# A change to a kernel

A Trainium2 kernel in raw Bass. Each change is traced through the code before it is run; then its result is given, and at the end why.

## The inputs

From the reference program:

~~~python
kernel_name = 'mk_conv_seq_d1_conv_nhwc64_3f3014'
_drawn_inputs = setup_inputs
def setup_inputs(seed: int = 0):
    np.random.seed(seed)
    _w = jnp.asarray
    def _rec_inputs():
        import jax
        import jax.numpy as jnp
        _gk = jax.random.key(seed)
        x = -8.161e-05 + 0.9999 * jax.random.normal(jax.random.fold_in(_gk, 1), (8, 512, 207, 64), jnp.float32)
        return x
    x = _rec_inputs()
    def _L0_conv_setup():
        import jax, jax.numpy as jnp
        import numpy as np
        from jax import lax
        _DEC_LO = np.array([-0.010597401784997278, 0.032883011666982945, 0.030841381835986965, -0.18703481171888114, -0.02798376941698385, 0.6308807679295904, 0.7148465705525415, 0.23037781330885523], dtype=np.float32)
        _DEC_HI = np.array([-0.23037781330885523, 0.7148465705525415, -0.6308807679295904, -0.02798376941698385, 0.18703481171888114, 0.030841381835986965, -0.032883011666982945, -0.010597401784997278], dtype=np.float32)
        _L = 8
        _LEVEL = 3
        _ANA_K = jnp.asarray(np.stack([_DEC_LO[::-1].copy(), _DEC_HI[::-1].copy()]))[:, None, :]
        _SYN_K = jnp.asarray(np.stack([_DEC_LO, _DEC_HI]))[None, :, :]
        def _dwt(sig):
            out = lax.conv_general_dilated(sig[:, None, :], _ANA_K, (2,), [(_L - 2, _L - 1)], dimension_numbers=('NCH', 'OIH', 'NCH'))
            return (out[:, 0], out[:, 1])
        def _idwt(ca, cd):
            lhs = jnp.stack([ca, cd], axis=1)
            out = lax.conv_general_dilated(lhs, _SYN_K, (1,), [(1, 1)], lhs_dilation=(2,), dimension_numbers=('NCH', 'OIH', 'NCH'))
            return out[:, 0]
        key = jax.random.key(seed)
        ks = jax.random.split(key, 4)
        B, T, N, D = (8, 512, 207, 64)
        x = jax.random.normal(ks[0], (B, T, N, D), dtype=jnp.float32)
        component_weights = jax.random.normal(ks[1], (_LEVEL + 1, 1, 1, D, 1), dtype=jnp.float32) * 0.2
        proj_w = jax.random.normal(ks[2], (D, D), dtype=jnp.float32) * (1.0 / np.sqrt(D).astype(np.float32))
        proj_b = jax.random.normal(ks[3], (D,), dtype=jnp.float32) * 0.01
        return {'x': x, 'component_weights': component_weights, 'proj_w': proj_w, 'proj_b': proj_b}
    _L0_conv_all = _L0_conv_setup()
    _L0_conv_in = {k: v for k, v in _L0_conv_all.items() if k in ('component_weights', 'proj_w', 'proj_b', )}
    del _L0_conv_all
    return {
        "x": x,
        "L0_conv_component_weights": _L0_conv_in["component_weights"],
        "L0_conv_proj_w": _L0_conv_in["proj_w"],
        "L0_conv_proj_b": _L0_conv_in["proj_b"],
    }
def setup_inputs(seed=0):
    import zlib
    import numpy as np
    out = dict(_drawn_inputs(seed))
    spreads = {}
    factors = {'L0_conv_proj_b': 4.73}
    for name, (base, spread) in spreads.items():
        noise = np.random.default_rng([zlib.crc32(name.encode()), seed]).standard_normal(out[name].shape)
        drawn = base * np.exp(spread * noise) if base else spread * noise
        out[name] = jnp.asarray(drawn.astype(out[name].dtype))
    for name, factor in factors.items():
        out[name] = (out[name] * factor).astype(out[name].dtype)
    return out
~~~

## The kernel

This version passes the check below. Parts that the changes do not touch are left out, as marked.

~~~python
import concourse.bass as bass
from concourse import mybir
from contextlib import ExitStack
import itertools
import numpy as np
BATCH, TIME, NODES, CHANNELS = 8, 512, 207, 64
LEVELS = 3
COMPONENTS = LEVELS + 1
PERIOD = 2 ** LEVELS
WINDOW = 128
WINDOWS = TIME // WINDOW
HALF = WINDOW // 2
STEP = HALF // PERIOD
CORE = [STEP, STEP, 2 * STEP, 4 * STEP]
HALO = [6, 6, 5, 3]
HALO_COLS = sum(HALO)
HALF_COLS = HALF + HALO_COLS
QUAD = 32
PART_WINDOWS = 2
PARTS = WINDOWS // PART_WINDOWS
PART_COLS = PART_WINDOWS * WINDOW + HALO_COLS
SEAM = PART_WINDOWS * WINDOW
TAIL_AT = PART_COLS + SEAM
PAIR_COLS = TAIL_AT + QUAD
PAIR = 2 * CHANNELS
PAIRS = 4
GROUP = PAIRS * PAIR
NODE_COLS = GROUP // 2
ORDER = [2, 3, 0, 1]
PLACE = [ORDER.index(w) for w in range(WINDOWS)]
UNITS = [(2, 3), (0, 1)]
LATE, EARLY = 0, 1
HIGH_AT, AGAIN_AT, LOW_AT, BIAS_AT = 0, HALO_COLS, 2 * HALO_COLS, 3 * HALO_COLS
BIAS_PARTS = 3
SLOTS = 4
SLOT_NODES = 18
SLOT_PAIRS = SLOT_NODES // 2
SLOT = SLOT_NODES * CHANNELS
SLOTS_ALL = BATCH * NODES // SLOT_NODES
TURNS = SLOTS_ALL // SLOTS
GROUPS = SLOTS * SLOT_PAIRS // PAIRS
COEF_SETS = 3
SETS = 3
TURN_USES = GROUPS // SETS
LOOP_SLOT = 144
DEC_LO = np.array([-0.010597401784997278, 0.032883011666982945, 0.030841381835986965, -0.18703481171888114,
                   -0.02798376941698385, 0.6308807679295904, 0.7148465705525415, 0.23037781330885523], np.float32)
DEC_HI = np.array([-0.23037781330885523, 0.7148465705525415, -0.6308807679295904, -0.02798376941698385,
# ... lines 49 to 68 left out
    cols = []
# ... lines 70 to 102 left out
    first = 0
# ... lines 104 to 109 left out
def wavelet_mix(nc, x, comp_w, w_t, bias, analysis_m, synthesis_m, edge_m, out):
    fp32 = mybir.dt.float32
    fp32r = mybir.dt.float32r
    ALU = mybir.AluOpType
    ACT = mybir.ActivationFunctionType
    ENG = mybir.EngineType
    def by_window(ap):
        return ap.rearrange("b (w p) n d -> b p w (n d)", p=WINDOW)
    x_view, out_view = by_window(x), by_window(out)
    with ExitStack() as ctx:
        def sb(name, shape, dtype=fp32):
            return ctx.enter_context(nc.sbuf_tensor(name, shape, dtype))
        def pb(name, shape):
            return ctx.enter_context(nc.psum_tensor(name, shape, fp32))
        def sem(name):
            return ctx.enter_context(nc.semaphore(name))
# ... lines 126 to 141 left out
        coefs_sb = sb("coefs_sb", [PAIR, COEF_SETS * PAIRS, PAIR_COLS])
        proj_hi = [[sb(f"proj_hi{w}_{i}", [WINDOW, GROUP], fp32r) for i in range(SETS)] for w in range(WINDOWS)]
        proj_lo = [[sb(f"proj_lo{w}_{i}", [WINDOW, GROUP], fp32r) for i in range(SETS)] for w in range(WINDOWS)]
        tail_sb = sb("tail_sb", [QUAD, GROUP])
        tail_lo = [sb(f"tail_lo{i}", [QUAD, GROUP], fp32r) for i in range(SETS)]
        stack_sb = sb("stack_sb", [2 * HALF, 2 * SETS, GROUP], fp32r)
        coefs_ps = pb("coefs_ps", [PAIR, PARTS, 512])
# ... lines 149 to 167 left out
        stored = [sem(f"stored{s}") for s in range(SLOTS)]
        half_analysed = sem("half_analysed")
        analysed = sem("analysed")
        scaled = sem("scaled")
        seamed = sem("seamed")
        projected = sem("projected")
        hi_copied = sem("hi_copied")
        lo_copied = sem("lo_copied")
        turned = sem("turned")
        tail_hi_copied = sem("tail_hi_copied")
        tail_lo_copied = sem("tail_lo_copied")
        edge_moved = {w: sem(f"edge_moved{w}") for w in (1, 2, 3)}
        edges_sent = [[sem(f"edges_sent{u}_{i}") for i in range(SETS)] for u in range(2)]
        half_synthesised = sem("half_synthesised")
        synthesised = sem("synthesised")
        summed = sem("summed")
        SLOT_DMAS = 2
        WARM_UP = 8
        LAST_NODES = PAIRS * 2
        FIRST_NODES = [0, 4, 10, SLOT_NODES]
        EDGE_SENDS = 4 * 16
        STACK_DMAS = 2 * BIAS_PARTS
        half_rows = [slice(0, HALF), slice(HALF, 2 * HALF)]
        node_rows = [slice(0, CHANNELS), slice(CHANNELS, 2 * CHANNELS)]
        def coefs_of(g, p):
            return coefs_sb[:, (g % COEF_SETS) * PAIRS + p, :]
        def own_cols(w):
            at = (w // PART_WINDOWS) * PART_COLS + (w % PART_WINDOWS) * WINDOW
            return slice(at, at + WINDOW)
        first_banks = [[coefs_ps[:, 0, :], coefs_ps[:, 1, :]], [proj_ps[0][:, 0, :], proj_ps[0][:, 1, :]],
                       [proj_ps[1][:, 0, :], proj_ps[1][:, 1, :]], [synth_ps[0][:, :], synth_ps[1][:, :]]]
        def proj_of(w):
            return proj_ps[PLACE[w] % 2]
        def stack_of(g, u):
            return stack_sb[:, u * SETS + g % SETS, :]
        def build_scale(engine, part):
# ... lines 204 to 213 left out
        def _(sp):
            def slot_views(k, view, first=0, last=SLOT_NODES):
                s = k % SLOTS
                node = k * SLOT_NODES + first
                end = k * SLOT_NODES + last
                parts = []
                while node < end:
                    b, n = node // NODES, node % NODES
                    count = min(end - node, NODES - n)
                    at = s * SLOT + (node - k * SLOT_NODES) * CHANNELS
                    parts.append((view[b, :, :, n * CHANNELS:(n + count) * CHANNELS],
                                  x_sb[:, :, at:at + count * CHANNELS]))
                    node += count
                return parts
            def halves(parts):
                if len(parts) == SLOT_DMAS:
                    return parts
                (dram, slot), = parts
                return [(dram[:, 0:2, :], slot[:, 0:2, :]), (dram[:, 2:4, :], slot[:, 2:4, :])]
            def load_slot(k):
                for dram, slot in halves(slot_views(k, x_view)):
                    sp.dma_start(slot, dram).then_inc(loaded[k % SLOTS], 16)
            def store_slot(k):
                for dram, slot in halves(slot_views(k, out_view)):
                    sp.dma_start(dram, slot).then_inc(stored[k % SLOTS], 16)
            for i in range(3):
                (dram, slot), = slot_views(0, x_view, FIRST_NODES[i], FIRST_NODES[i + 1])
                sp.dma_start(slot, dram).then_inc(first_loaded[i], 16)
            sp.wait_ge(consts_loaded, 16 * 2)
            load_slot(1)
            sp.wait_ge(rest_built, 2)
            sp.wait_ge(bias_split, 2)
            sp.wait_ge(stacks_cleared, 2)
            for half in range(2):
                for part in range(BIAS_PARTS):
                    row = half * HALF + BIAS_AT + part
                    each = bias_parts[:, part, :].bitcast(fp32).unsqueeze(1).to_broadcast([1, 2 * SETS, GROUP])
                    sp.dma_start(stack_sb[row:row + 1, :, :].bitcast(fp32), each).then_inc(stacks_set, 16)
            for k in range(2, SLOTS - 1):
                load_slot(k)
            for k in range(SLOTS_ALL):
                turn, s = k // SLOTS, k % SLOTS
                groups = turn * GROUPS + -(-(s + 1) * SLOT_PAIRS // PAIRS)
                ahead = k + SLOTS - 1
                if ahead < SLOTS_ALL:
                    if k > 0:
                        before = k - 1
                        sp.wait_ge(stored[before % SLOTS], (before // SLOTS + 1) * 16 * SLOT_DMAS)
                    load_slot(ahead)
                if k == SLOTS_ALL - 1:
                    break
                sp.wait_ge(summed, groups * WINDOWS)
                store_slot(k)
            last_k, groups = SLOTS_ALL - 1, TURNS * GROUPS
            (dram, slot), = slot_views(last_k, out_view, 0, SLOT_NODES - LAST_NODES)
            sp.wait_ge(summed, (groups - 1) * WINDOWS)
            sp.dma_start(dram, slot).then_inc(stored[SLOTS - 1], 16)
            (dram, slot), = slot_views(last_k, out_view, SLOT_NODES - LAST_NODES, SLOT_NODES)
            for done, first in ((2, 2), (4, 0)):
                sp.wait_ge(summed, (groups - 1) * WINDOWS + done)
                sp.dma_start(dram[:, first:first + 2, :], slot[:, first:first + 2, :]).then_inc(stored[SLOTS - 1], 16)
            for s in range(SLOTS - 1):
                sp.wait_ge(stored[s], TURNS * 16 * SLOT_DMAS)
            sp.wait_ge(stored[SLOTS - 1], (TURNS - 1) * 16 * SLOT_DMAS + 16 * 3)
        @block.gpsimd
        def _(pool):
            nc.gpsimd.memset(stack_sb[:, EARLY * SETS:(EARLY + 1) * SETS, :].bitcast(fp32), 0.0).then_inc(stacks_cleared, 1)
            pool.wait_ge(comp_loaded, 2 * 16)
            build_scale(nc.gpsimd, 0).then_inc(scale_built, 1)
            def add_seam(turn, g, p):
                done = (turn * GROUPS + g) * PAIRS + p
                coefs = coefs_of(g, p)
                halo, own = coefs[:, SEAM:SEAM + HALO_COLS], coefs[:, PART_COLS:PART_COLS + HALO_COLS]
                pool.wait_ge(scaled, done + 1)
                nc.gpsimd.tensor_tensor(own, halo, own, ALU.add).then_inc(seamed, 1)
            def split_tail(turn, g):
                pool.wait_ge(tail_hi_copied, turn * GROUPS + g + 1)
                nc.gpsimd.tensor_tensor(tail_lo[g % SETS][0:HALO_COLS, :], tail_sb[0:HALO_COLS, :],
                                        stack_of(g, LATE)[0:HALO_COLS, :].bitcast(fp32),
                                        ALU.subtract).then_inc(tail_lo_copied, 1)
            def await_edge(turn, g, w):
                pool.wait_ge(hi_copied, (turn * GROUPS + g) * WINDOWS + (PLACE[w] + 1))
                pool.wait_ge(lo_copied, (turn * GROUPS + g) * WINDOWS + (PLACE[w] + 1))
            def await_tail(turn, g):
                pool.wait_ge(tail_lo_copied, turn * GROUPS + g + 1)
            def send_edge(g, u, half, high, low):
                sent = edges_sent[u][g % SETS]
                for at, source in ((AGAIN_AT, high), (LOW_AT, low)):
                    rows = slice(half * HALF + at, half * HALF + at + HALO_COLS)
                    pool.dma_start(stack_of(g, u)[rows, :].bitcast(fp32),
                                   source[0:HALO_COLS, :].bitcast(fp32)).then_inc(sent, 16)
            def send_window(g, w, u, half):
                send_edge(g, u, half, proj_hi[w][g % SETS], proj_lo[w][g % SETS])
            def send_tail(g):
                send_edge(g, LATE, 0, stack_of(g, LATE), tail_lo[g % SETS])
            def turn_of(turn, first=False, last=False):
                for g in range(GROUPS):
                    def seam_ahead(p):
                        if g + 1 < GROUPS:
                            add_seam(turn, g + 1, p)
                        elif not last:
                            add_seam(turn + 1, 0, p)
                    behind = (turn, g - 1) if g > 0 else (turn - 1, GROUPS - 1)
                    if not (first and g == 0):
                        await_edge(*behind, 1)
                    seam_ahead(0)
                    if not (first and g == 0):
                        send_window(behind[1], 1, EARLY, 1)
                    await_edge(turn, g, 3)
                    seam_ahead(1)
                    send_window(g, 2, EARLY, 0)
                    send_window(g, 3, LATE, 1)
                    split_tail(turn, g)
                    await_tail(turn, g)
                    seam_ahead(2)
                    send_tail(g)
                    seam_ahead(3)
            for p in range(PAIRS):
                add_seam(0, 0, p)
            turn_of(0, first=True)
            with nc.Fori(1, TURNS - 1, engines=(ENG.Pool,), hint_back_edge=True) as turn:
                turn_of(turn)
            turn_of(TURNS - 1, last=True)
            await_edge(TURNS - 1, GROUPS - 1, 1)
            send_window(GROUPS - 1, 1, EARLY, 1)
        @block.tensor
        def _(pe):
            pe.wait_ge(warm_cleared, 1)
# ... lines 342 to 355 left out
            def analyse_first(turn, g, p, first):
                local = g * PAIRS + p
                slot = local // SLOT_PAIRS
                if first and slot == 0:
                    for i in range(3):
                        if 2 * local == FIRST_NODES[i]:
                            pe.wait_ge(first_loaded[i], 16)
                elif local % SLOT_PAIRS == 0:
                    before = 0 if slot == 0 else 16 * SLOT_DMAS
                    pe.wait_ge(loaded[slot], turn * (16 * SLOT_DMAS) + before)
                bank = None
                if first and g == 0:
                    bank = first_banks[p]
                else:
                    pe.wait_ge(scaled, (turn * GROUPS + g) * PAIRS + p)
                cols = pair_cols(g, p)
                analyse_half(0, 0, True, False, bank)(cols)
                analyse_half(2, 1, True, False, bank)(cols)
                analyse_half(1, 0, False, False, bank)(cols)
                analyse_half(3, 1, False, False, bank)(cols).then_inc(half_analysed, 1)
            def analyse_second(turn, g, p, first=False):
                pe.wait_ge(half_analysed, (turn * GROUPS + g) * PAIRS + (p + 1))
                bank = first_banks[p] if first and g == 0 else None
                cols = pair_cols(g, p)
                analyse_half(2, 0, False, False, bank)(cols)
                analyse_half(0, 1, False, False, bank)(cols)
                analyse_half(3, 0, False, True, bank)(cols)
                analyse_half(1, 1, False, True, bank)(cols).then_inc(analysed, 1)
            def project(turn, g, w, pairs, first):
                group = turn * GROUPS + g
                if pairs[0] == 0:
                    if w in UNITS[LATE]:
                        if not (first and g == 0):
                            pe.wait_ge(lo_copied, group * WINDOWS + (PLACE[w] - 1))
                    else:
                        pe.wait_ge(lo_copied, group * WINDOWS + (PLACE[w] - 1))
                        if w == ORDER[3]:
                            pe.wait_ge(turned, group + 1)
                for p in pairs:
                    if w == ORDER[0]:
                        pe.wait_ge(seamed, group * PAIRS + (p + 1))
                    for node in range(2):
                        out_cols = proj_of(w)[:, node, 0:NODE_COLS].rearrange("k (h p c) -> k h p c", h=2, p=PAIRS)
                        rows = node_rows[node]
                        mm = nc.tensor.matmul(out_cols[:, :, p, :], coefs_of(g, p)[rows, own_cols(w)],
                                              w_sb[rows, rows].rearrange("k (h c) -> k h c", h=2),
                                              start=True, stop=True, skip_group_check=True)
                if pairs[-1] == PAIRS - 1 and w != ORDER[1]:
                    mm.then_inc(projected, 1)
            def project_tail(g):
                at = (g % COEF_SETS) * PAIRS
                for node in range(2):
                    rows = node_rows[node]
                    mm = nc.tensor.matmul(proj_of(ORDER[1])[:, node, NODE_COLS:NODE_COLS + PAIRS * QUAD], w_sb[rows, :],
                                          coefs_sb[rows, at:at + PAIRS, TAIL_AT:TAIL_AT + QUAD],
                                          start=True, stop=True, skip_group_check=True)
                mm.then_inc(projected, 1)
# ... lines 413 to 418 left out
            def synthesise_first(turn, g, u, steps, first):
                group = turn * GROUPS + g
                if steps[0] == 0:
                    pe.wait_ge(lo_copied, group * WINDOWS + (2 * u + 2))
                    if not (first and g == 0 and u == 0):
                        pe.wait_ge(summed, group * WINDOWS + 2 * u)
                for step in steps:
                    weight, low, high = products(g, u)[step]
                    nc.tensor.matmul(synth_ps[0][:, :], weight[half_rows[0], :], low[half_rows[0], :],
                                     start=step == 0, stop=False, skip_group_check=True)
                    mm = nc.tensor.matmul(synth_ps[1][:, :], weight[half_rows[1], :], high[half_rows[1], :],
                                          start=step == 0, stop=False, skip_group_check=True)
                if steps[-1] == 2:
                    mm.then_inc(half_synthesised, 1)
            def synthesise_second(turn, g, u):
                group = turn * GROUPS + g
                pe.wait_ge(half_synthesised, group * 2 + (u + 1))
                for weight, low, high in products(g, u):
                    nc.tensor.matmul(synth_ps[1][:, :], weight[half_rows[0], :], high[half_rows[0], :],
                                     start=False, stop=False, skip_group_check=True)
                    nc.tensor.matmul(synth_ps[0][:, :], weight[half_rows[1], :], low[half_rows[1], :],
                                     start=False, stop=False, skip_group_check=True)
                if u == LATE:
                    pe.wait_ge(tail_hi_copied, group + 1)
                    pe.wait_ge(edge_moved[3], group + 1)
                else:
                    pe.wait_ge(edge_moved[2], group + 1)
                    pe.wait_ge(edge_moved[1], group + 1)
                pe.wait_ge(edges_sent[u][g % SETS], (turn * TURN_USES + (g // SETS + 1)) * EDGE_SENDS)
                stack = stack_of(g, u)
                nc.tensor.matmul(synth_ps[1][:, :], edge_all[half_rows[0], :], stack[half_rows[0], :],
                                 start=False, stop=True, skip_group_check=True)
                nc.tensor.matmul(synth_ps[0][:, :], edge_all[half_rows[1], :], stack[half_rows[1], :],
                                 start=False, stop=True, skip_group_check=True).then_inc(synthesised, 1)
            def turn_of(turn, first=False, last=False):
                for g in range(GROUPS):
                    start = first and g == 0
                    opening = first and g == 1
                    behind = (turn, g - 1) if g > 0 else (turn - 1, GROUPS - 1)
                    ahead = (turn, g + 1) if g + 1 < GROUPS else (turn + 1, 0)
                    early = first and g + 1 < GROUPS
                    def first_ahead(p):
                        if not (last and g + 1 == GROUPS):
                            analyse_first(*ahead, p, early)
                    def second_ahead(p):
                        if not (last and g + 1 == GROUPS):
                            analyse_second(*ahead, p)
                    first_ahead(0)
                    project(turn, g, 2, [0, 1, 2, 3], first)
                    second_ahead(0)
                    project(turn, g, 3, [0, 1, 2, 3], first)
                    project_tail(g)
                    first_ahead(1)
                    if opening:
                        pe.wait_ge(lo_built, 2)
                        pe.wait_ge(stacks_set, 16 * STACK_DMAS)
                    if not start:
                        synthesise_first(*behind, LATE, [0, 1, 2], opening)
                    second_ahead(1)
                    if not start:
                        synthesise_second(*behind, LATE)
                    first_ahead(2)
                    project(turn, g, 0, [0, 1, 2, 3], first)
                    second_ahead(2)
                    project(turn, g, 1, [0, 1, 2, 3], first)
                    if not start:
                        synthesise_first(*behind, EARLY, [0], False)
                    first_ahead(3)
                    if not start:
                        synthesise_first(*behind, EARLY, [1, 2], False)
                    second_ahead(3)
                    if not start:
                        synthesise_second(*behind, EARLY)
            for p in range(PAIRS):
                analyse_first(0, 0, p, True)
                analyse_second(0, 0, p, True)
            pe.wait_ge(w_loaded, 2 * 16)
            pe.wait_ge(scaled, PAIRS)
            turn_of(0, first=True)
            with nc.Fori(1, TURNS - 1, engines=(ENG.PE,), hint_back_edge=True, head_slot={ENG.PE: LOOP_SLOT}) as turn:
                turn_of(turn)
            turn_of(TURNS - 1, last=True)
            for u in (LATE, EARLY):
                synthesise_first(TURNS - 1, GROUPS - 1, u, [0, 1, 2], False)
                synthesise_second(TURNS - 1, GROUPS - 1, u)
        @block.scalar
        def _(act):
            act.dma_start(analysis_sb[:, :], analysis_m).then_inc(analysis_loaded, 16)
            for half in node_rows:
                act.dma_start(comp_sb[half, :], comp_w).then_inc(comp_loaded, 16)
            act.wait_ge(cleared, 1)
            for half in node_rows:
                act.dma_start(w_sb[half, half], w_t).then_inc(w_loaded, 16)
            act.dma_start(synthesis_sb[:, :], synthesis_m).then_inc(consts_loaded, 16)
            act.dma_start(edge_sb[:, :, :].rearrange("k v t -> k (v t)"), edge_m).then_inc(consts_loaded, 16)
            act.dma_start(bias_sb[:, :], bias).then_inc(bias_loaded, 16)
            act.wait_ge(consts_loaded, 16 * 2)
            nc.scalar.activation(synthesis_hi[:, :], synthesis_sb[:, :], ACT.Copy).then_inc(hi_built, 1)
            nc.scalar.activation(edge_hi[:, :, :], edge_sb[:, :, :], ACT.Copy).then_inc(hi_built, 1)
            act.wait_ge(bias_loaded, 16)
            nc.scalar.activation(bias_parts[:, 0, :], bias_sb[:, :], ACT.Copy).then_inc(bias_split, 1)
            act.wait_ge(rest_built, 1)
            nc.scalar.activation(bias_parts[:, 1, :], bias_rest[:, :], ACT.Copy).then_inc(bias_split, 1)
            def copy_high(turn, g, w, first):
                group = turn * GROUPS + g
                act.wait_ge(projected, group * WINDOWS + (PLACE[w] + 1))
                if not (first and g < SETS):
                    act.wait_ge(synthesised, group * 2 + ((1 if w == 3 else 2) - 2 * SETS))
                nc.scalar.activation(proj_hi[w][g % SETS][:, :].rearrange("k (n c) -> k n c", n=2),
                                     proj_of(w)[:, :, 0:NODE_COLS], ACT.Copy).then_inc(hi_copied, 1)
            def copy_tail_high(turn, g, first):
                group = turn * GROUPS + g
                act.wait_ge(turned, group + 1)
                if not (first and g < SETS):
                    act.wait_ge(synthesised, group * 2 + (1 - 2 * SETS))
                nc.scalar.activation(stack_of(g, LATE)[0:HALO_COLS, :], tail_sb[0:HALO_COLS, :],
                                     ACT.Copy).then_inc(tail_hi_copied, 1)
            def move_edge(turn, g, w, u, half, first):
                group = turn * GROUPS + g
                act.wait_ge(hi_copied, group * WINDOWS + (PLACE[w] + 1))
                if not (first and g < SETS):
                    act.wait_ge(synthesised, group * 2 + (u + 1 - 2 * SETS))
                rows = slice(half * HALF, half * HALF + HALO_COLS)
                nc.scalar.activation(stack_of(g, u)[rows, :], proj_hi[w][g % SETS][0:HALO_COLS, :].bitcast(fp32),
                                     ACT.Copy).then_inc(edge_moved[w], 1)
            def turn_of(turn, first=False):
                for g in range(GROUPS):
                    copy_high(turn, g, 2, first)
                    copy_high(turn, g, 3, first)
                    move_edge(turn, g, 2, EARLY, 0, first)
                    move_edge(turn, g, 3, LATE, 1, first)
                    copy_tail_high(turn, g, first)
                    copy_high(turn, g, 0, first)
                    copy_high(turn, g, 1, first)
                    move_edge(turn, g, 1, EARLY, 1, first)
            turn_of(0, first=True)
            with nc.Fori(1, TURNS, engines=(ENG.Activation,), hint_back_edge=True) as turn:
                turn_of(turn)
        @block.vector
        def _(dve):
            nc.vector.memset(warm_sb[:, :], 0.0).then_inc(warm_cleared, 1)
            nc.vector.memset(w_sb[:, :], 0.0).then_inc(cleared, 1)
            nc.vector.memset(coefs_sb[:, :, TAIL_AT + HALO_COLS:PAIR_COLS], 0.0)
            nc.vector.memset(stack_sb[:, LATE * SETS:(LATE + 1) * SETS, :].bitcast(fp32), 0.0).then_inc(stacks_cleared, 1)
            dve.wait_ge(comp_loaded, 2 * 16)
            build_scale(nc.vector, 1).then_inc(scale_built, 1)
            dve.wait_ge(scale_built, 2)
            def scale_pair(turn, g, p, first, opening=False):
                group = turn * GROUPS + g
                dve.wait_ge(analysed, group * PAIRS + (p + 1))
                if p == 0 and not (first and g < COEF_SETS):
                    dve.wait_ge(projected, (group - COEF_SETS + 1) * WINDOWS)
                coefs = coefs_of(g, p)[:, 0:PARTS * PART_COLS].rearrange("c (two k) -> c two k", two=PARTS)
                if opening and p == PAIRS - 1:
                    for part in range(PARTS):
                        last = nc.vector.tensor_tensor(coefs[:, part, :], first_banks[p][part][:, 0:PART_COLS],
                                                       scale_sb[:, part, :], ALU.mult)
                    last.then_inc(scaled, 1)
                else:
                    banks = proj_ps[p - 1] if opening and p > 0 else coefs_ps
                    nc.vector.tensor_tensor(coefs, banks[:, :, 0:PART_COLS], scale_sb[:, :, :],
                                            ALU.mult).then_inc(scaled, 1)
            def split_low(turn, g, w):
                dve.wait_ge(hi_copied, (turn * GROUPS + g) * WINDOWS + (PLACE[w] + 1))
                by_node = "k (n c) -> k n c"
                nc.vector.tensor_tensor(proj_lo[w][g % SETS][:, :].rearrange(by_node, n=2),
                                        proj_of(w)[:, :, 0:NODE_COLS],
                                        proj_hi[w][g % SETS][:, :].bitcast(fp32).rearrange(by_node, n=2),
                                        ALU.subtract).then_inc(lo_copied, 1)
            def turn_tail(turn, g, first):
                group = turn * GROUPS + g
                dve.wait_ge(projected, group * WINDOWS + 2)
                if not (first and g == 0):
                    dve.wait_ge(tail_lo_copied, group)
                for q in range(4):
                    cols = slice(q * PAIRS * QUAD, (q + 1) * PAIRS * QUAD)
                    last = nc.vector.transpose(tail_sb[:, cols],
                                               proj_of(ORDER[1])[q * QUAD:(q + 1) * QUAD, q // 2,
                                                                 NODE_COLS:NODE_COLS + PAIRS * QUAD])
                last.then_inc(turned, 1)
            def add_window(turn, g, w):
                group = turn * GROUPS + g
                dve.wait_ge(synthesised, group * 2 + (PLACE[w] // 2 + 1))
                cols = x_sb[:, w, g * GROUP:(g + 1) * GROUP].rearrange("t (p q c) -> t q p c", p=PAIRS, q=4)
                rec = synth_ps[PLACE[w] % 2][:, :].rearrange("t (q p c) -> t q p c", p=PAIRS, q=4)
                nc.vector.tensor_tensor(cols, rec, cols, ALU.add).then_inc(summed, 1)
            def turn_of(turn, first=False, last=False):
                for g in range(GROUPS):
                    behind = (turn, g - 1) if g > 0 else (turn - 1, GROUPS - 1)
                    ahead = (turn, g + 1) if g + 1 < GROUPS else (turn + 1, 0)
                    def scale_ahead(p):
                        if not (last and g + 1 == GROUPS):
                            scale_pair(*ahead, p, first)
                    def add_behind(w):
                        if not (first and g == 0):
                            add_window(*behind, w)
                    def add_before(w):
                        if not (first and g < 2):
                            add_window(*((turn, g - 2) if g > 1 else (turn - 1, GROUPS + g - 2)), w)
                    if not (first and g == 0):
                        split_low(*behind, 1)
                    add_before(0)
                    add_before(1)
                    scale_ahead(0)
                    split_low(turn, g, 2)
                    split_low(turn, g, 3)
                    scale_ahead(1)
                    turn_tail(turn, g, first)
                    add_behind(2)
                    add_behind(3)
                    scale_ahead(2)
                    split_low(turn, g, 0)
                    scale_ahead(3)
            scale_pair(0, 0, 0, True, opening=True)
            dve.wait_ge(hi_built, 2)
            nc.vector.tensor_tensor(synthesis_lo[:, :], synthesis_sb[:, :], synthesis_hi[:, :].bitcast(fp32),
                                    ALU.subtract).then_inc(lo_built, 1)
            nc.vector.tensor_tensor(edge_rest[:, :], edge_sb[:, 1, :], edge_hi[:, 1, :].bitcast(fp32),
                                    ALU.subtract).then_inc(rest_split, 1)
            dve.wait_ge(rest_split, 1)
            nc.vector.tensor_tensor(edge_all[:, :], edge_rest[:, :], edge_hi[:, 0, :].bitcast(fp32),
                                    ALU.add).then_inc(lo_built, 1)
            scale_pair(0, 0, 1, True, opening=True)
            dve.wait_ge(bias_split, 1)
            nc.vector.tensor_tensor(bias_rest[:, :], bias_sb[:, :], bias_parts[:, 0, :].bitcast(fp32),
                                    ALU.subtract).then_inc(rest_built, 1)
            scale_pair(0, 0, 2, True, opening=True)
            dve.wait_ge(bias_split, 2)
            nc.vector.tensor_tensor(bias_parts[:, 2, :], bias_rest[:, :], bias_parts[:, 1, :].bitcast(fp32),
                                    ALU.subtract).then_inc(rest_built, 1)
            scale_pair(0, 0, 3, True, opening=True)
            turn_of(0, first=True)
            with nc.Fori(1, TURNS - 1, engines=(ENG.DVE,), hint_back_edge=True) as turn:
                turn_of(turn)
            turn_of(TURNS - 1, last=True)
            split_low(TURNS - 1, GROUPS - 1, 1)
            for w in UNITS[EARLY]:
                add_window(TURNS - 1, GROUPS - 2, w)
            for w in ORDER:
                add_window(TURNS - 1, GROUPS - 1, w)
def kernel(x, L0_conv_component_weights, L0_conv_proj_w, L0_conv_proj_b):
    import concourse.bacc as bacc
    from concourse.bass_utils import run_bass_kernel_spmd
    analysis_m, synthesis_m, edge_m = constant_matrices()
    arrays = {
# ... lines 664 to 666 left out
        "bias": np.tile(np.asarray(L0_conv_proj_b).reshape(1, 2, 1, QUAD), (2, 1, PAIRS, 1)).reshape(1, GROUP),
# ... lines 668 to 672 left out
    args = [nc.dram_tensor(name, a.shape, mybir.dt.from_np(a.dtype), kind="ExternalInput").ap()
            for name, a in arrays.items()]
    out = nc.dram_tensor("out", (BATCH, TIME, NODES, CHANNELS), mybir.dt.float32, kind="ExternalOutput").ap()
# ... lines 676 to 679 left out
~~~

## The check

Each version is built for the chip and then run in the instruction-level simulator with its race detector on. The run must end, and the outputs must be finite and agree with the reference within bounds. A version can fail by a data race, a semaphore race, a deadlock, NaN or inf, wrong values, a read of memory that it has not written, or a refusal by the build. The simulator fills memory that was never written with NaN and refuses most reads of bytes that still belong to an earlier tile. The race detector takes semaphore waits and drains, with what follows from them, as order. Queue order serves between TensorE's matmuls and transposes, except in the row-tile case below; on another engine it does not order a compute instruction's write after an earlier compute instruction's read, whatever the distance. It also counts as data races, when nothing orders them, two engines on one PSUM bank and 32-partition quadrant, reads included; two matmuls from different row tiles of one tiling mode into one bank and quadrant; and two Pool instructions in which different Q7 cores both read or both write the same 16 partitions, the cores being counted from each operand's start partition. A wait on an engine's compute instruction covers its earlier compute instructions. Most reads of SBUF or PSUM bytes last written under another tensor's name are refused, padding included.

## Change 1, to the kernel above

~~~diff
--- before.py
+++ after.py
@@ -142,7 +142,8 @@
         coefs_sb = sb("coefs_sb", [PAIR, COEF_SETS * PAIRS, PAIR_COLS])
         proj_hi = [[sb(f"proj_hi{w}_{i}", [WINDOW, GROUP], fp32r) for i in range(SETS)] for w in range(WINDOWS)]
         proj_lo = [[sb(f"proj_lo{w}_{i}", [WINDOW, GROUP], fp32r) for i in range(SETS)] for w in range(WINDOWS)]
-        tail_sb = sb("tail_sb", [QUAD, GROUP])
+        tail_sb = sb("tail_sb", [4 * QUAD, PAIRS * QUAD])
+        tail_row = sb("tail_row", [QUAD, GROUP])
         tail_lo = [sb(f"tail_lo{i}", [QUAD, GROUP], fp32r) for i in range(SETS)]
         stack_sb = sb("stack_sb", [2 * HALF, 2 * SETS, GROUP], fp32r)
         coefs_ps = pb("coefs_ps", [PAIR, PARTS, 512])
@@ -174,6 +175,7 @@
         hi_copied = sem("hi_copied")
         lo_copied = sem("lo_copied")
         turned = sem("turned")
+        tail_moved = sem("tail_moved")
         tail_hi_copied = sem("tail_hi_copied")
         tail_lo_copied = sem("tail_lo_copied")
         edge_moved = {w: sem(f"edge_moved{w}") for w in (1, 2, 3)}
@@ -181,8 +183,10 @@
         half_synthesised = sem("half_synthesised")
         synthesised = sem("synthesised")
         summed = sem("summed")
-        SLOT_DMAS = 2
+        SLOT_DMAS = 4
+        TAIL_MOVES = 4
         WARM_UP = 8
+        QUIET = 4
         LAST_NODES = PAIRS * 2
         FIRST_NODES = [0, 4, 10, SLOT_NODES]
         EDGE_SENDS = 4 * 16
@@ -225,22 +229,35 @@
                                   x_sb[:, :, at:at + count * CHANNELS]))
                     node += count
                 return parts
-            def halves(parts):
-                if len(parts) == SLOT_DMAS:
-                    return parts
+            def pieces(parts):
+                if len(parts) == 2:
+                    return [(dram[:, w:w + 2, :], slot[:, w:w + 2, :]) for dram, slot in parts for w in (0, 2)]
                 (dram, slot), = parts
-                return [(dram[:, 0:2, :], slot[:, 0:2, :]), (dram[:, 2:4, :], slot[:, 2:4, :])]
-            def load_slot(k):
-                for dram, slot in halves(slot_views(k, x_view)):
+                return [(dram[:, w, :], slot[:, w, :]) for w in range(WINDOWS)]
+            def await_tick(turn, tick):
+                pair = (turn * GROUPS + 1) * PAIRS + tick + 1
+                if turn >= 0 and pair <= TURNS * GROUPS * PAIRS:
+                    sp.wait_ge(analysed, pair)
+            def first_tick(k, loading):
+                turn, s = k // SLOTS, k % SLOTS
+                at = s * 2 * SLOT_DMAS + 4 * PAIRS + 2 + (SLOT_DMAS if loading else 0)
+                return (turn, at) if s < 2 else (turn + 1, at - GROUPS * PAIRS + QUIET)
+            def load_slot(k, paced=True):
+                turn, tick = first_tick(k - SLOTS, True)
+                for i, (dram, slot) in enumerate(pieces(slot_views(k, x_view))):
+                    if paced:
+                        await_tick(turn, tick + i)
                     sp.dma_start(slot, dram).then_inc(loaded[k % SLOTS], 16)
             def store_slot(k):
-                for dram, slot in halves(slot_views(k, out_view)):
+                turn, tick = first_tick(k, False)
+                for i, (dram, slot) in enumerate(pieces(slot_views(k, out_view))):
+                    await_tick(turn, tick + i)
                     sp.dma_start(dram, slot).then_inc(stored[k % SLOTS], 16)
             for i in range(3):
                 (dram, slot), = slot_views(0, x_view, FIRST_NODES[i], FIRST_NODES[i + 1])
                 sp.dma_start(slot, dram).then_inc(first_loaded[i], 16)
             sp.wait_ge(consts_loaded, 16 * 2)
-            load_slot(1)
+            load_slot(1, False)
             sp.wait_ge(rest_built, 2)
             sp.wait_ge(bias_split, 2)
             sp.wait_ge(stacks_cleared, 2)
@@ -249,21 +266,16 @@
                     row = half * HALF + BIAS_AT + part
                     each = bias_parts[:, part, :].bitcast(fp32).unsqueeze(1).to_broadcast([1, 2 * SETS, GROUP])
                     sp.dma_start(stack_sb[row:row + 1, :, :].bitcast(fp32), each).then_inc(stacks_set, 16)
-            for k in range(2, SLOTS - 1):
+            for k in range(2, SLOTS):
                 load_slot(k)
-            for k in range(SLOTS_ALL):
+            for k in range(SLOTS_ALL - 1):
                 turn, s = k // SLOTS, k % SLOTS
                 groups = turn * GROUPS + -(-(s + 1) * SLOT_PAIRS // PAIRS)
-                ahead = k + SLOTS - 1
-                if ahead < SLOTS_ALL:
-                    if k > 0:
-                        before = k - 1
-                        sp.wait_ge(stored[before % SLOTS], (before // SLOTS + 1) * 16 * SLOT_DMAS)
-                    load_slot(ahead)
-                if k == SLOTS_ALL - 1:
-                    break
                 sp.wait_ge(summed, groups * WINDOWS)
                 store_slot(k)
+                if k + SLOTS < SLOTS_ALL:
+                    sp.wait_ge(stored[s], (turn + 1) * 16 * SLOT_DMAS)
+                    load_slot(k + SLOTS)
             last_k, groups = SLOTS_ALL - 1, TURNS * GROUPS
             (dram, slot), = slot_views(last_k, out_view, 0, SLOT_NODES - LAST_NODES)
             sp.wait_ge(summed, (groups - 1) * WINDOWS)
@@ -288,7 +300,7 @@
                 nc.gpsimd.tensor_tensor(own, halo, own, ALU.add).then_inc(seamed, 1)
             def split_tail(turn, g):
                 pool.wait_ge(tail_hi_copied, turn * GROUPS + g + 1)
-                nc.gpsimd.tensor_tensor(tail_lo[g % SETS][0:HALO_COLS, :], tail_sb[0:HALO_COLS, :],
+                nc.gpsimd.tensor_tensor(tail_lo[g % SETS][0:HALO_COLS, :], tail_row[0:HALO_COLS, :],
                                         stack_of(g, LATE)[0:HALO_COLS, :].bitcast(fp32),
                                         ALU.subtract).then_inc(tail_lo_copied, 1)
             def await_edge(turn, g, w):
@@ -306,36 +318,31 @@
                 send_edge(g, u, half, proj_hi[w][g % SETS], proj_lo[w][g % SETS])
             def send_tail(g):
                 send_edge(g, LATE, 0, stack_of(g, LATE), tail_lo[g % SETS])
-            def turn_of(turn, first=False, last=False):
+            def turn_of(turn, last=False):
                 for g in range(GROUPS):
                     def seam_ahead(p):
                         if g + 1 < GROUPS:
                             add_seam(turn, g + 1, p)
                         elif not last:
                             add_seam(turn + 1, 0, p)
-                    behind = (turn, g - 1) if g > 0 else (turn - 1, GROUPS - 1)
-                    if not (first and g == 0):
-                        await_edge(*behind, 1)
                     seam_ahead(0)
-                    if not (first and g == 0):
-                        send_window(behind[1], 1, EARLY, 1)
                     await_edge(turn, g, 3)
                     seam_ahead(1)
                     send_window(g, 2, EARLY, 0)
                     send_window(g, 3, LATE, 1)
+                    seam_ahead(2)
                     split_tail(turn, g)
                     await_tail(turn, g)
-                    seam_ahead(2)
+                    await_edge(turn, g, 1)
+                    seam_ahead(3)
                     send_tail(g)
-                    seam_ahead(3)
+                    send_window(g, 1, EARLY, 1)
             for p in range(PAIRS):
                 add_seam(0, 0, p)
-            turn_of(0, first=True)
+            turn_of(0)
             with nc.Fori(1, TURNS - 1, engines=(ENG.Pool,), hint_back_edge=True) as turn:
                 turn_of(turn)
             turn_of(TURNS - 1, last=True)
-            await_edge(TURNS - 1, GROUPS - 1, 1)
-            send_window(GROUPS - 1, 1, EARLY, 1)
         @block.tensor
         def _(pe):
             pe.wait_ge(warm_cleared, 1)
@@ -452,11 +459,12 @@
                                  start=False, stop=True, skip_group_check=True).then_inc(synthesised, 1)
             def turn_of(turn, first=False, last=False):
                 for g in range(GROUPS):
-                    start = first and g == 0
-                    opening = first and g == 1
-                    behind = (turn, g - 1) if g > 0 else (turn - 1, GROUPS - 1)
                     ahead = (turn, g + 1) if g + 1 < GROUPS else (turn + 1, 0)
                     early = first and g + 1 < GROUPS
+                    behind = (turn, g - 1) if g > 0 else (turn - 1, GROUPS - 1)
+                    twice = (turn, g - 2) if g > 1 else (turn - 1, GROUPS + g - 2)
+                    with_late, with_early = not (first and g < 1), not (first and g < 2)
+                    opening = first and g == 1
                     def first_ahead(p):
                         if not (last and g + 1 == GROUPS):
                             analyse_first(*ahead, p, early)
@@ -464,43 +472,49 @@
                         if not (last and g + 1 == GROUPS):
                             analyse_second(*ahead, p)
                     first_ahead(0)
-                    project(turn, g, 2, [0, 1, 2, 3], first)
+                    project(turn, g, 2, [2, 3], first)
                     second_ahead(0)
                     project(turn, g, 3, [0, 1, 2, 3], first)
                     project_tail(g)
+                    if with_early:
+                        synthesise_first(*twice, EARLY, [0], False)
                     first_ahead(1)
+                    if with_early:
+                        synthesise_first(*twice, EARLY, [1, 2], False)
+                    second_ahead(1)
+                    if with_early:
+                        synthesise_second(*twice, EARLY)
+                    project(turn, g, 0, [0, 1], first)
+                    first_ahead(2)
+                    project(turn, g, 0, [2, 3], first)
+                    second_ahead(2)
+                    project(turn, g, 1, [0, 1, 2, 3], first)
                     if opening:
                         pe.wait_ge(lo_built, 2)
                         pe.wait_ge(stacks_set, 16 * STACK_DMAS)
-                    if not start:
-                        synthesise_first(*behind, LATE, [0, 1, 2], opening)
-                    second_ahead(1)
-                    if not start:
+                    if with_late:
+                        synthesise_first(*behind, LATE, [0], opening)
+                    first_ahead(3)
+                    if with_late:
+                        synthesise_first(*behind, LATE, [1, 2], opening)
+                    second_ahead(3)
+                    if with_late:
                         synthesise_second(*behind, LATE)
-                    first_ahead(2)
-                    project(turn, g, 0, [0, 1, 2, 3], first)
-                    second_ahead(2)
-                    project(turn, g, 1, [0, 1, 2, 3], first)
-                    if not start:
-                        synthesise_first(*behind, EARLY, [0], False)
-                    first_ahead(3)
-                    if not start:
-                        synthesise_first(*behind, EARLY, [1, 2], False)
-                    second_ahead(3)
-                    if not start:
-                        synthesise_second(*behind, EARLY)
+                    if not (last and g + 1 == GROUPS):
+                        project(*ahead, 2, [0, 1], False)
             for p in range(PAIRS):
                 analyse_first(0, 0, p, True)
                 analyse_second(0, 0, p, True)
             pe.wait_ge(w_loaded, 2 * 16)
             pe.wait_ge(scaled, PAIRS)
+            project(0, 0, 2, [0, 1], True)
             turn_of(0, first=True)
             with nc.Fori(1, TURNS - 1, engines=(ENG.PE,), hint_back_edge=True, head_slot={ENG.PE: LOOP_SLOT}) as turn:
                 turn_of(turn)
             turn_of(TURNS - 1, last=True)
-            for u in (LATE, EARLY):
-                synthesise_first(TURNS - 1, GROUPS - 1, u, [0, 1, 2], False)
-                synthesise_second(TURNS - 1, GROUPS - 1, u)
+            for g, u in ((GROUPS - 2, EARLY), (GROUPS - 1, LATE), (GROUPS - 1, EARLY)):
+                synthesise_first(TURNS - 1, g, u, [0, 1, 2], False)
+                synthesise_second(TURNS - 1, g, u)
         @block.scalar
         def _(act):
             act.dma_start(analysis_sb[:, :], analysis_m).then_inc(analysis_loaded, 16)
@@ -526,12 +540,22 @@
                     act.wait_ge(synthesised, group * 2 + ((1 if w == 3 else 2) - 2 * SETS))
                 nc.scalar.activation(proj_hi[w][g % SETS][:, :].rearrange("k (n c) -> k n c", n=2),
                                      proj_of(w)[:, :, 0:NODE_COLS], ACT.Copy).then_inc(hi_copied, 1)
+            def move_tail(turn, g, first):
+                group = turn * GROUPS + g
+                act.wait_ge(turned, group + 1)
+                if not (first and g == 0):
+                    act.wait_ge(tail_hi_copied, group)
+                    act.wait_ge(tail_lo_copied, group)
+                for q in range(4):
+                    cols = slice(q * PAIRS * QUAD, (q + 1) * PAIRS * QUAD)
+                    nc.scalar.activation(tail_row[0:HALO_COLS, cols], tail_sb[q * QUAD:q * QUAD + HALO_COLS, :],
+                                         ACT.Copy).then_inc(tail_moved, 1)
             def copy_tail_high(turn, g, first):
                 group = turn * GROUPS + g
-                act.wait_ge(turned, group + 1)
+                act.wait_ge(tail_moved, (group + 1) * TAIL_MOVES)
                 if not (first and g < SETS):
                     act.wait_ge(synthesised, group * 2 + (1 - 2 * SETS))
-                nc.scalar.activation(stack_of(g, LATE)[0:HALO_COLS, :], tail_sb[0:HALO_COLS, :],
+                nc.scalar.activation(stack_of(g, LATE)[0:HALO_COLS, :], tail_row[0:HALO_COLS, :],
                                      ACT.Copy).then_inc(tail_hi_copied, 1)
             def move_edge(turn, g, w, u, half, first):
                 group = turn * GROUPS + g
@@ -546,8 +570,9 @@
                     copy_high(turn, g, 2, first)
                     copy_high(turn, g, 3, first)
                     move_edge(turn, g, 2, EARLY, 0, first)
+                    move_tail(turn, g, first)
+                    copy_tail_high(turn, g, first)
                     move_edge(turn, g, 3, LATE, 1, first)
-                    copy_tail_high(turn, g, first)
                     copy_high(turn, g, 0, first)
                     copy_high(turn, g, 1, first)
                     move_edge(turn, g, 1, EARLY, 1, first)
@@ -589,12 +614,11 @@
                 group = turn * GROUPS + g
                 dve.wait_ge(projected, group * WINDOWS + 2)
                 if not (first and g == 0):
-                    dve.wait_ge(tail_lo_copied, group)
-                for q in range(4):
-                    cols = slice(q * PAIRS * QUAD, (q + 1) * PAIRS * QUAD)
-                    last = nc.vector.transpose(tail_sb[:, cols],
-                                               proj_of(ORDER[1])[q * QUAD:(q + 1) * QUAD, q // 2,
-                                                                 NODE_COLS:NODE_COLS + PAIRS * QUAD])
+                    dve.wait_ge(tail_moved, group * TAIL_MOVES)
+                for node in range(2):
+                    rows = node_rows[node]
+                    last = nc.vector.transpose(tail_sb[rows, :],
+                                               proj_of(ORDER[1])[rows, node, NODE_COLS:NODE_COLS + PAIRS * QUAD])
                 last.then_inc(turned, 1)
             def add_window(turn, g, w):
                 group = turn * GROUPS + g
@@ -604,30 +628,25 @@
                 nc.vector.tensor_tensor(cols, rec, cols, ALU.add).then_inc(summed, 1)
             def turn_of(turn, first=False, last=False):
                 for g in range(GROUPS):
-                    behind = (turn, g - 1) if g > 0 else (turn - 1, GROUPS - 1)
                     ahead = (turn, g + 1) if g + 1 < GROUPS else (turn + 1, 0)
                     def scale_ahead(p):
                         if not (last and g + 1 == GROUPS):
                             scale_pair(*ahead, p, first)
-                    def add_behind(w):
-                        if not (first and g == 0):
-                            add_window(*behind, w)
-                    def add_before(w):
+                    def add_twice_behind(w):
                         if not (first and g < 2):
                             add_window(*((turn, g - 2) if g > 1 else (turn - 1, GROUPS + g - 2)), w)
-                    if not (first and g == 0):
-                        split_low(*behind, 1)
-                    add_before(0)
-                    add_before(1)
+                    add_twice_behind(2)
+                    add_twice_behind(3)
                     scale_ahead(0)
                     split_low(turn, g, 2)
+                    turn_tail(turn, g, first)
                     split_low(turn, g, 3)
                     scale_ahead(1)
-                    turn_tail(turn, g, first)
-                    add_behind(2)
-                    add_behind(3)
+                    add_twice_behind(0)
+                    add_twice_behind(1)
                     scale_ahead(2)
                     split_low(turn, g, 0)
+                    split_low(turn, g, 1)
                     scale_ahead(3)
             scale_pair(0, 0, 0, True, opening=True)
             dve.wait_ge(hi_built, 2)
@@ -651,11 +670,9 @@
             with nc.Fori(1, TURNS - 1, engines=(ENG.DVE,), hint_back_edge=True) as turn:
                 turn_of(turn)
             turn_of(TURNS - 1, last=True)
-            split_low(TURNS - 1, GROUPS - 1, 1)
-            for w in UNITS[EARLY]:
-                add_window(TURNS - 1, GROUPS - 2, w)
-            for w in ORDER:
-                add_window(TURNS - 1, GROUPS - 1, w)
+            for g in (GROUPS - 2, GROUPS - 1):
+                for w in ORDER:
+                    add_window(TURNS - 1, g, w)
 def kernel(x, L0_conv_component_weights, L0_conv_proj_w, L0_conv_proj_b):
     import concourse.bacc as bacc
     from concourse.bass_utils import run_bass_kernel_spmd
~~~

### Trace

1. Hunks in order.
- `tail_sb` becomes [128, 128]; new `tail_row` [32, 512]; new semaphore `tail_moved`.
- `SLOT_DMAS` 2 to 4; new `TAIL_MOVES = 4`, `QUIET = 4`.
- SP: `pieces` gives four DMAs per slot; each load and store piece is paced on `analysed`; slot 3 is loaded in the prologue; load k+4 follows store k.
- Pool: `split_tail` reads `tail_row`; `send_window(g, 1, ...)` moves into the same group; order of `seamed`, `edges_sent` changes.
- PE: window 2 is projected in two halves, [0, 1] at the end of the previous group; EARLY synthesis runs two groups behind, LATE one behind; the epilogue lists three units. Touches `proj_ps`, `synth_ps`, `projected`, `synthesised`.
- ACT: new `move_tail` (`tail_sb` to `tail_row`); `copy_tail_high` waits on `tail_moved`; `move_edge` for window 3 now follows it.
- DVE: `turn_tail` does two transposes of 64 partitions; in `turn_of` it moves in front of `split_low(turn, g, 3)`; all `add_window` calls run two groups behind.

2. Constants. SLOTS_ALL = 8·207/18 = 92, TURNS = 23, GROUPS = 4·9/4 = 9, PLACE = [2, 3, 0, 1], HALO_COLS = 20, NODE_COLS = 256. `proj_of(2)` and `proj_of(0)` are `proj_ps[0]`; `proj_of(3)` and `proj_of(1)` are `proj_ps[1]`. The declarations of `proj_ps`, `analyse_half`, `products` and `pair_cols` are left out. The printed `first_banks` uses `proj_ps[1][:, 0, :]` beside `coefs_ps[:, 0, :]` of 512 fp32, and the tail writes columns 256:384 of a node slice, so each `[:, node, :]` is one bank (2+2+2+2 = 8 banks).

3. PE epilogue count. In the main loop, group G issues EARLY(G−2), then LATE(G−1). The order is L0, E0, L1, E1, ..., which matches `half_synthesised` waits of `group * 2 + (u + 1)`. The last group, G = 206 (g = 8), issues EARLY(204) and LATE(205). The epilogue then gives (7, EARLY) = 205, (8, LATE), (8, EARLY). Total 414 = 2·207, nothing doubled. DVE adds two behind up to group 204, and its epilogue adds 205 and 206 in `ORDER`. `summed` reaches 828 and the order 2, 3, 0, 1 per group is kept.

4. Can the new orders deadlock? Group 2: PE `synthesise_first(0, EARLY)` waits `summed >= 2`; DVE `add_twice_behind(2)`, `(3)` wait `synthesised >= 1`, given by L0 in PE group 1. `add_twice_behind(0)` waits `synthesised >= 2`; E0 needs `edges_sent[EARLY][0] >= 64`, sent by Pool in group 0. Pool's `await_edge(turn, g, 1)` stands before `seam_ahead(3)`; it needs `lo_copied >= 4G+4`, from DVE `split_low(turn, g, 1)`, which precedes `scale_ahead(3)` and needs only PE `project(g, 1)`. `project(*ahead, 2, [0, 1], False)` waits `lo_copied >= 4(G+1) − 1` and `seamed` for pairs 0 and 1 of G+1, all issued earlier. `turn_tail` waits `projected >= 4G+2` and `tail_moved >= 4G`; `move_tail(G−1)` waits `turned >= G`, `tail_lo_copied >= G−1`. No cycle appears.

5. SP pacing, middle turn t (base 36t). Slot 0: store tick 18, waits `analysed >= 36t+23..26`; load tick 22, `36t+27..30`; the data is first needed at pair 36(t+1)+1. Slot 1: store tick 26, load tick 30, up to `36t+38`; needed at 36t+46. Slot 2: at = 34 gives (t+1, 2), load (t+1, 6), up to 36(t+1)+14; needed at 36(t+1)+19. Slot 3: load (t+1, 14), up to 36(t+1)+22; needed at +28. In the prologue k = 2 waits for pairs 11..14 and k = 3 for 19..22, both before need. Every pace value lies ahead of the first use, and `pair <= 828` guards the end. Each `load_slot` and `store_slot` gives 64 increments, matching `16 * SLOT_DMAS`; the final `stored[3]` wait is 22·64 + 48. A load follows `stored[s] >= (turn+1)·64`, itself after `summed`, so `x_sb` is ordered.

6. The tail path. `tail_sb[rows, :]` is [64, 128] and the source is [64, 128]; both nodes cover all 128 partitions before `turned`. `move_tail` reads rows q·32..q·32+20 and writes `tail_row[0:20, cols]` over all 512 columns, the rows its readers use. Overwrites of `tail_row` wait on `tail_hi_copied` and `tail_lo_copied`; overwrites of `tail_sb` wait on `tail_moved`. Start partitions 0, 32, 64, 96 are quadrant starts. For a ScalarE copy between different start partitions, the unchanged `move_edge` writes from partition 64 while reading from 0; beyond that the Trainium skill does not say, so the build stays a small open risk.

7. Who reads `proj_ps[1]` after `projected` reaches 4G+2? Group 0:
- PE: `project(2, [2, 3])` gives `projected = 1`; `project(3)` gives none; `project_tail` gives `projected = 2`.
- ACT `copy_high(turn, g, 3)`: `act.wait_ge(projected, group * WINDOWS + (PLACE[w] + 1))` is `>= 2`; it reads `proj_of(3)[:, :, 0:NODE_COLS]`, both banks, all four quadrants.
- DVE `turn_tail`: `dve.wait_ge(projected, group * WINDOWS + 2)` is `>= 2`; it reads `proj_of(ORDER[1])[rows, node, 256:384]`, bank 0 on quadrants 0 and 1, bank 1 on quadrants 2 and 3.
Both are released by the same increment. Is there an order between them?

8. The old order. `split_low(turn, g, 3)` preceded `turn_tail` and carried `dve.wait_ge(hi_copied, ... + (PLACE[w] + 1))`, that is `hi_copied >= 4G+2`, the completion of `copy_high(3)`. That wait kept the transposes behind ACT's read.

9. The new order is `split_low(turn, g, 2)`, `turn_tail`, `split_low(turn, g, 3)`. The waits DVE has passed in `turn_of` before the transposes in group 0: `analysed >= 5`, `hi_copied >= 1` (only `copy_high(2)`), `projected >= 2`. In group G the extra `tail_moved >= 4G` belongs to ACT's previous group, before `copy_high(G, 2)`. No PE wait behind `analysed` or `projected` at that point involves `hi_copied >= 4G+2`, since that copy needs `projected >= 4G+2` itself. In the other direction `copy_high(3)` never waits on `turned`; `move_tail` does, but comes later on ACT's queue. Nothing orders the two.

10. Disjoint columns and read against read do not help. The Trainium skill, "PSUM — Partial Sum Buffer", states that ScalarE and VectorE on one bank and quadrant collide even when both only read and touch disjoint columns. The check counts this as a data race, reads included. It exists in group 0 and in every group after.

11. Remaining PSUM reuse. `project(g, 1)` waits `lo_copied >= 4G+2` and `turned >= G+1`, closing its writes into `proj_ps[1]`. `project(g, 3)` waits `lo_copied >= 4G`, the previous `split_low(1)`. `project(2, [2, 3])` follows [0, 1] on the PE queue after its wait. `synth_ps` overwrites wait `summed >= 4·group + 2u`. These close.

12. Weighing. Counts, pacing and the tail buffers hold; the build risk in step 6 is small. The certain fault is the unordered pair `copy_high(0, 0, 3)` on ScalarE and `turn_tail(0, 0)` on VectorE in the banks of `proj_ps[1]`, met in the first group on any schedule, as no wait links them. The run is expected to stop there with a PSUM bank conflict reported as a data race.

Verdict before the run: it fails with a data race (chance of passing: 4 in 100).

### Result

The version failed with a data race.

~~~text
PsumBankConflict: PSUM bank conflict (core 0): Activation READ(proj_ps1) and the earlier DVE READ(proj_ps1) both use PSUM bank 4, partitions 0-31, and nothing orders them: the earlier instruction is DVE instruction #29 and engine Activation is only synchronized with DVE instructions through #26.
Prior Instruction I-6841 : DVE StreamTranspose wait:S[projected]>=2 out=[dt.float32@tail_sb_set:[[128, 64], [1, 128]]] in=[dt.float32@proj_ps1_set+256:[[1024, 64], [1, 128]]] 
Current Instruction I-6095 : ACT Activation wait:S[projected]>=2 out=[dt.float32r@proj_hi3_0_set:[[512, 128], [1, 512]]] in=[dt.float32@proj_ps1_set:[[1024, 128], [512, 2], [1, 256]], 0, 1, 0] func=ActivationFunctionType.Copy  update:S[hi_copied]++1
~~~

## Trying a fix

Steps 7 to 10 found this: `copy_high` for window 3 (ACT I-6095) and the first `turn_tail` transpose (DVE I-6841) both start on `projected >= 2` and meet in bank 4, partitions 0-31. The transposes must wait for `hi_copied >= 4G+2`, which keeps the new DVE order.

~~~diff
--- before.py
+++ after.py
@@ -613,5 +613,5 @@
             def turn_tail(turn, g, first):
                 group = turn * GROUPS + g
-                dve.wait_ge(projected, group * WINDOWS + 2)
+                dve.wait_ge(hi_copied, group * WINDOWS + (PLACE[ORDER[1]] + 1))
                 if not (first and g == 0):
                     dve.wait_ge(tail_moved, group * TAIL_MOVES)
~~~

`PLACE[ORDER[1]] + 1` is 2, so the transposes follow the completed window 3 copy, which itself waited for `projected >= 4G+2`; the tail matmuls stay ordered before them. That copy never waits on this group's `turned`, so no cycle arises. The following `split_low` already needed the same count. Later writes and copies in this bank pair wait on `turned` or `lo_copied`. Remaining risk is a hidden fault in the reordered synthesis, the pacing or the 64-partition transpose layout. Chance of passing: 86 in 100.

The patched version passed the check.

The run confirms that the wait orders the transposes behind the window 3 copy, and no second fault shows; the patched version was not run on a chip. The patch cures the fault with a real semaphore dependency. It gives up only the overlap of the transposes with that copy; `turn_tail` still precedes `split_low(turn, g, 3)`. The try says that the transposes must wait for the copy, but the order could also run the other way, with a wait for `turned >= group + 1` in `copy_high` for window 3; that was not run. The change's other hunks were not tested one by one.

## Why change 1 failed

The rule is the check's: two engines on one PSUM bank and quadrant need an order, reads included. In the original kernel `split_low(turn, g, 3)` ran first, and its `hi_copied` wait protected the transposes too.

A chip is at risk where the two reads overlap in time: the Trainium skill, "PSUM — Partial Sum Buffer", reports a `PSUM_COLLISION` error and wrong data for such ScalarE and VectorE reads; not run on a chip here.

The trace in hindsight. Steps 7 to 10 decided it, and they hold. Step 1 calls each load and store piece paced on `analysed`; `load_slot(1, False)` and the direct `dma_start` calls for the first and the last slot are not. Step 4 says that `split_low(turn, g, 1)` needs only `project(g, 1)`; its wait is on `hi_copied`, so it needs ScalarE's `copy_high` for window 1 as well. Neither slip bears on the fault. Step 2 inferred one bank per `[:, node, :]` from the printed `first_banks` and the tail's columns, since the declarations are left out; the message agrees with it, with a row of 1024 and a node step of 512. Step 6 left open whether the build accepts the `move_tail` copies from partitions 32, 64 and 96; the run reached the simulator, so it does. The patched version keeps the counts, pacing and tail buffers of steps 3 to 6 and 11, and its pass showed no second fault.

To carry over. When calls are reordered on one engine's queue in raw Bass, list the waits each moved PSUM access inherited from the calls formerly ahead of it. Two engines on one bank and quadrant need an order from waits or drains, direct or through other engines, even for reads of disjoint columns; waiting for the same increment gives none.
